# A change to a kernel

A Trainium2 kernel in raw Bass for eight cores. Each change is traced through the code before it is run; then its result is given, and at the end why.

## The inputs

The reference program's inputs, by name, type and shape, before any split over the cores:

~~~text
x: float32 [16, 128, 256]
ctx_2048: float32 [16, 128, 256]
mask_1x1x2048x2048_if1: int32 [1, 1, 256, 256]
mask_BxS2_bk0: bool [16, 128]
L0_attn_slope_rate: float32 [16, 1, 1]
L0_attn_w_qkv: float32 [6144, 256]
L0_attn_w_gate: float32 [2048, 256]
L0_attn_w_out: float32 [256, 2048]
L0_attn_norm_w: float32 [2048]
L0_xattn_wq: float32 [128, 128]
L0_xattn_bq: float32 [128]
L0_xattn_wk: float32 [128, 128]
L0_xattn_bk: float32 [128]
L0_xattn_wv: float32 [128, 128]
L0_xattn_bv: float32 [128]
L0_xattn_wo: float32 [128, 128]
L0_xattn_bo: float32 [128]
L0_ffn_gate_w: float32 [8, 256]
L0_ffn_shared_wg: float32 [352, 256]
L0_ffn_shared_wu: float32 [352, 256]
L0_ffn_shared_wd: float32 [256, 352]
L0_ffn_exp_wg: float32 [8, 176, 256]
L0_ffn_exp_wu: float32 [8, 176, 256]
L0_ffn_exp_wd: float32 [8, 256, 176]
L1_attn_Wq: float32 [256, 2048]
L1_attn_Wk: float32 [256, 1024]
L1_attn_Wv: float32 [256, 1024]
L1_attn_Wg: float32 [256, 8]
L1_attn_Wc: float32 [2048, 256]
L1_attn_bc: float32 [256]
L1_xattn_wq: float32 [256, 2048]
L1_xattn_wk: float32 [256, 512]
L1_xattn_wv: float32 [256, 512]
L1_xattn_wo: float32 [2048, 256]
L1_xattn_wk_ctx: float32 [256, 512]
L1_xattn_wv_ctx: float32 [256, 512]
L1_xattn_q_norm_w: float32 [128]
L1_xattn_k_norm_w: float32 [128]
L1_ffn_W_router: float32 [256, 8]
L1_ffn_W_gate: float32 [256, 688]
L1_ffn_W_up: float32 [256, 688]
L1_ffn_W_down: float32 [688, 256]
L1_ffn_sA_gate: float32 [256, 8]
L1_ffn_sB_gate: float32 [8, 688]
L1_ffn_sA_up: float32 [256, 8]
L1_ffn_sB_up: float32 [8, 688]
L1_ffn_sA_down: float32 [688, 8]
L1_ffn_sB_down: float32 [8, 256]
L1_ffn_A_gate: float32 [8, 256, 8]
L1_ffn_B_gate: float32 [8, 8, 688]
L1_ffn_A_up: float32 [8, 256, 8]
L1_ffn_B_up: float32 [8, 8, 688]
L1_ffn_A_down: float32 [8, 688, 8]
L1_ffn_B_down: float32 [8, 8, 256]
L1_ffn_expert_bias: float32 [8]
L2_attn_Wq: float32 [256, 32, 64]
L2_attn_bq: float32 [32, 64]
L2_attn_Wk: float32 [256, 8, 64]
L2_attn_bk: float32 [8, 64]
L2_attn_Wv: float32 [256, 8, 64]
L2_attn_bv: float32 [8, 64]
L2_attn_Wo: float32 [32, 64, 256]
L2_attn_bo: float32 [256]
L2_attn_sinks: float32 [32]
L2_ffn_A: float32 [8, 64, 256]
L2_ffn_Bw: float32 [8, 256, 64]
L2_ffn_Wg: float32 [8, 256]
L3_attn_Ws: float32 [256, 32]
L3_attn_Wa: float32 [256, 32]
L3_attn_Wo: float32 [256, 256]
L3_attn_bo: float32 [256]
L3_ffn_gate_w: float32 [16, 256]
L3_ffn_w1: float32 [16, 352, 256]
L3_ffn_w2: float32 [16, 256, 176]
L3_ffn_shared_w1: float32 [704, 256]
L3_ffn_shared_w2: float32 [256, 352]
~~~

## The kernel

This version passes the check below. Parts that the changes do not touch are left out, as marked.

~~~python
from contextlib import ExitStack
import concourse.bass as bass
import numpy as np
from concourse import mybir
F32 = mybir.dt.float32
F32R = mybir.dt.float32r
I32 = mybir.dt.int32
U8 = mybir.dt.uint8
ALU = mybir.AluOpType
ACT = mybir.ActivationFunctionType
AX = mybir.AxisListType.X
P = 128
B = 2
D = 256
KD = D // P
N = B * P
# ... lines 17 to 34 left out
class Core:
    def __init__(self, nc, ctx, dram):
# ... lines 37 to 42 left out
        self.bank = [ctx.enter_context(nc.psum_tensor(f"bank{i}", [P, 512], F32)) for i in range(8)]
# ... lines 44 to 46 left out
        self.half = self.sb("half_sb", [P, 4])
# ... lines 48 to 53 left out
        self.x_added, self.stats_done, self.mv_done, self.eps_done, self.rstd_done = (
            own("x_added"), own("norm_stats_done"), own("norm_mv_done"), own("norm_eps_done"), own("norm_rstd_done"))
# ... lines 56 to 59 left out
        self.weights_loaded = {n[2:]: own(f"weights_loaded_{n[2:]}") for n in dram if n.startswith("w_") and n != "w_L0a"}
        self.first_loaded = own("weights_loaded_L0a_first")
        self.pair_loaded = [own(f"weights_loaded_L0a_pair{r}") for r in range(HEAD_PAIRS)]
        self.ident = self.constant("ident")
        self.memory_mask = self.arena[:, MASK_AT:MASK_AT + B * P // 4]
    def sb(self, name, shape, dt=F32, ctx=None):
        return (ctx or self.ctx).enter_context(self.nc.sbuf_tensor(name, shape, dt))
    def sem(self, name):
        self.sems_used += 1
        return self.shared_sems[self.sems_used - 1]
# ... lines 70 to 74 left out
    def x_step(self, b):
        return self.x_added if b < B - 1 else self.sublayer_done
    def constant(self, name):
        lo, hi = CONST_AT[name]
        return self.const[:, lo:hi]
# ... lines 80 to 104 left out
        def carve(*shape):
            size = int(np.prod(shape))
            a = area[:, taken[0]:taken[0] + size]
            taken[0] += size
            assert taken[0] <= hi, (taken[0], hi)
            if len(shape) == 2:
                return a.rearrange("p (a b) -> p a b", a=shape[0])
            if len(shape) == 3:
                return a.rearrange("p (a b c) -> p a b c", a=shape[0], b=shape[1])
            return a
# ... lines 115 to 123 left out
HEAD_PAIRS = 8
# ... lines 125 to 128 left out
    for _ in range(count):
        core.nc.tensor.matmul(bank[:, D:D + P], core.ident, core.ident, start=True, stop=True)
def norm_of(core, n, b):
    at = core.norm_sb[:, n % 2, b, :]
# ... lines 133 to 152 left out
        stats, mv, _ = norm_of(core, n, b)
# ... lines 154 to 165 left out
    stats, mv, _ = norm_of(core, n, B - 1)
    core.nc.vector.bn_aggr(mv, stats).then_inc(core.mv_done, 1)
    for b in range(B):
        _, mv, rstd = norm_of(core, n, b)
# ... lines 170 to 174 left out
    _, _, rstd = norm_of(core, n, b)
    pool.wait_ge(core.eps_done, B * n + b + 1)
    core.nc.gpsimd.tensor_tensor(rstd, rstd, core.half[:, 0:1], ALU.pow).then_inc(core.rstd_done, 1)
def normalise(core, s, tokens=None, before_low=None):
# ... lines 179 to 213 left out
def norm_state(core, name, carve, turn_to_features=True, exact_carve=None):
# ... lines 215 to 223 left out
        self.nc, self.weights, self.width = core.nc, weights, weights.shape[1] // KD
# ... lines 225 to 232 left out
        columns = lambda part, k: exact(part[:, k * self.width:(k + 1) * self.width])
# ... lines 234 to 247 left out
    def __init__(self, core, name, chunks, routed, gated, slots, low_slots, exact_carve, low_carve=None, select_carve=None):
        self.core, self.nc, self.name = core, core.nc, name
# ... lines 250 to 264 left out
        sem = lambda n: core.sem(f"{name}_{n}")
# ... lines 266 to 298 left out
    sem = lambda name: core.sem(f"L0a_{name}")
    carve, exact_carve = core.work("L0a"), core.exact_work()
# ... lines 301 to 305 left out
    qT, kT, gate, ow, sq, z = (carve(2, N) for _ in range(6))
# ... lines 307 to 309 left out
    q_bank, k_bank, _, g_bank, s_bank, o_bank = core.bank_n[0:6]
    v_bank, y_bank = core.bank[2][:, :], core.bank[6][:, :]
# ... lines 312 to 322 left out
    qT_done, kT_done, v_done, gate_done = sem("qT_done"), sem("kT_done"), sem("v_done"), sem("gate_done")
# ... lines 324 to 373 left out
        for step in range(H + 2):
# ... lines 375 to 470 left out
        for step in range(H + 1):
# ... lines 472 to 540 left out
def channel_cross_attention(core):
# ... lines 542 to 544 left out
    SM, PT = 6, 12
# ... lines 546 to 549 left out
    SCALE = 1.0 / float(np.sqrt(np.float32(C)))
    w = core.weights("L0x")
    block = core.sublayer()
    sem = lambda name: core.sem(f"L0x_{name}")
    carve = core.work("L0x")
# ... lines 555 to 563 left out
    sm, probs, pT = carve(SM, 2 * D), carve(SM, 2 * D), carve(PT, 2 * D)
    biased, sin_part = pT, sm
# ... lines 566 to 569 left out
    peak_neg = carve(SM, 2)
    total_inv, oT = carve(2, D), carve(2, D)
    bank = core.bank
    t_bank, o_bank, s_bank = bank[0:2], bank[2:4], bank[4:8]
# ... lines 574 to 579 left out
    cos_done, sin_done, roped = sem("cos_done"), sem("sin_done"), sem("roped")
    v_made, v_done = sem("v_made"), sem("v_done")
# ... lines 582 to 584 left out
    scores_made, masked, peak_done = sem("scores_made"), sem("masked"), sem("peak_done")
    exp_done, p_turned, pT_done, o_made = sem("exp_done"), sem("p_turned"), sem("pT_done"), sem("o_made")
    inverted, oT_done, y_made = sem("inverted"), sem("oT_done"), sem("y_made")
    n_vector, _, _ = normalise(core, s, tokens=q_all)
    both = lambda a: a.rearrange("p b d -> p (b d)")
# ... lines 590 to 660 left out
        for step in range(made_at(SEQS - 1) + 6):
# ... lines 662 to 734 left out
        for step in range(UNITS + PT_LAG):
# ... lines 736 to 768 left out
        cos = core.constant("cos0").unsqueeze(1).to_broadcast([P, 2, D])
        sin = core.constant("sin0").unsqueeze(1).to_broadcast([P, 2, D])
        pair = lambda a: a.rearrange("p (b d) -> p b d", b=2)
# ... lines 772 to 783 left out
        bv = w["bv"].unsqueeze(1).to_broadcast([P, 4, P])
# ... lines 785 to 799 left out
            nc.vector.scalar_tensor_tensor(out=xb, in0=o_bank[i][:, 0:D], scalar=w["bo"], in1=xb,
                                           op0=ALU.add, op1=ALU.add).then_inc(core.x_step(i), 1)
            begin_norm(core, s["n"] + 1, dve, i)
        for step in range(made_at(SEQS - 1) + 8):
# ... lines 804 to 825 left out
def router(core, name, E, top, kind, s, gate_split, carve, exact_carve, bias=None, scale=1.0, floor=0.0, ones=0):
    nc = core.nc
    R, KEPT = E + ones, E + 8 - top
# ... lines 829 to 831 left out
    score, left, kept, share, sums = of_psum(32, E), of_psum(64, KEPT), of_psum(112, E), of_psum(144, R), core.bank[7][:, 178:178 + B]
    listed, best, total = carve(B, KEPT), carve(B, 8), carve(B)
    share_parts, shareT = exact_carve(B, P), exact_carve(N)
    assert kind == "sigmoid" or scale == 2.0 ** round(np.log2(scale))
    sem = lambda n: core.sem(f"{name}_{n}")
# ... lines 837 to 920 left out
    sem = lambda n: core.sem(f"{name}_{n}")
    carve = core.work(name)
# ... lines 923 to 930 left out
    g_bank, u_bank, c_bank, y_bank = core.bank_n[0:2], core.bank_n[2:4], core.bank_n[4:6], core.bank[6]
# ... lines 932 to 999 left out
        for step in range(chunks + LAG):
# ... lines 1001 to 1024 left out
        for step in range(chunks + 1):
# ... lines 1026 to 1078 left out
    sem = lambda n: core.sem(f"L2f_{n}")
    carve, exact_carve = core.work("L2f"), core.exact_work(2 * CH * W + 2 * KD * 8 + CH * P)
# ... lines 1081 to 1087 left out
    g_bank, y_bank = core.bank_n[0:CH], core.bank[6]
# ... lines 1089 to 1157 left out
        for _ in r_vector(dve):
# ... lines 1159 to 1177 left out
def power_attention(core):
    nc, HQ, HK, OFFSET, EPS = core.nc, 16, 8, 6.906768, 1e-6
    SCALE = 1.0 / 128 ** 0.5
# ... lines 1181 to 1187 left out
    sem = lambda n: core.sem(f"L1a_{n}")
    carve, exact_carve = core.work("L1a"), core.exact_work()
# ... lines 1190 to 1195 left out
    qT, kT, a, decay = (carve(2, N) for _ in range(4))
# ... lines 1197 to 1200 left out
    q_bank, k_bank, w_bank, s_bank = core.bank_n[0], core.bank_n[1], core.bank[1][:, N:2 * N], core.bank_n[3]
    on_bank, y_bank, v_bank = core.bank[4:6], (core.bank[2][:, :], core.bank[6][:, :]), core.bank[7][:, :]
# ... lines 1203 to 1212 left out
    k_made, v_made, q_made, kT_done, v_done, qT_done = (
        sem("k_made"), sem("v_made"), sem("q_made"), sem("kT_done"), sem("v_done"), sem("qT_done"))
# ... lines 1215 to 1218 left out
    zh_done, zl_done, y_made, x_step = sem("zh_done"), sem("zl_done"), sem("y_made"), sem("x_step")
# ... lines 1220 to 1240 left out
        for step in range(HQ + 2):
# ... lines 1242 to 1263 left out
        for step in range(HQ + 4):
# ... lines 1265 to 1359 left out
        nc.scalar.activation(soft, soft, ACT.Ln, bias=1.0).then_inc(soft_done, 1)
        round_v(0)
        for step in range(HQ + 2):
# ... lines 1363 to 1439 left out
        for step in range(HQ + 4):
# ... lines 1441 to 1480 left out
def rotary_cross_attention(core):
    nc, EPS, HD = core.nc, 1e-6, 128
    w = core.weights("L1x")
    proj = {n: w[n].rearrange("p (k n) -> p k n", k=KD) for n in ("q", "k", "v", "kc", "vc")}
    wo = w["o"].rearrange("p (h n) -> p h n", h=16)
    KINDS = ["k", "kc", "q0", "v", "vc", "q1", "q2", "q3"]
    NP, NU = 2 * len(KINDS), 16
    ROPES = [n for n in range(NP) if KINDS[n % 8][0] != "v"]
    VALUES = [n for n in range(NP) if KINDS[n % 8][0] == "v"]
    NR, NV = len(ROPES), len(VALUES)
    LEAD, LAG_T, LAG_O, LAG_Y, LAG_X = 8, 2, 3, 4, 3
    STEPS = LEAD + NU + LAG_Y
# ... lines 1493 to 1496 left out
    sem = lambda n: core.sem(f"L1x_{n}")
# ... lines 1498 to 1501 left out
    raw, cos_part, sin_part, turned_in = carve(2, 512), carve(2, 512), carve(2, 512), carve(2, 512)
    square = carve(512)
    sums = carve(2, 24)
    qT, kT, v = carve(2, 16, P), carve(2, 4, 2 * P), carve(2, 2, 512)
    sm, probs, pT, oT = s["xn"].rearrange("p (a b) d -> p a (b d)", a=2), carve(2, 512), carve(2, 512), carve(2, 256)
    peak, peak_neg, total = carve(2, 2), carve(2, 2), carve(2, 2)
# ... lines 1508 to 1510 left out
    p_bank, x_bank, s_bank, t_bank, o_bank, y_bank = (
# ... lines 1512 to 1514 left out
    piece_made, raw_done, square_done, sums_done, factor_done = (
        sem("piece_made"), sem("raw_done"), sem("square_done"), sem("sums_done"), sem("factor_done"))
    reduced, parts_done, roped, rope_turned, rope_done, v_done = (
        sem("reduced"), sem("parts_done"), sem("roped"), sem("rope_turned"), sem("rope_done"), sem("v_done"))
    added = sem("pool_added")
    scores_made, masked, peak_done, exp_done, total_inv, p_done = (
        sem("scores_made"), sem("masked"), sem("peak_done"), sem("exp_done"), sem("total_inv"), sem("p_done"))
    p_turned, pT_done, o_made, oT_done, y_made = (
# ... lines 1523 to 1530 left out
    def _(pool):
        nc.gpsimd.memset(minus_one, -1.0)
        for step in range(LEAD + NU):
            if step in ROPES:
                r, i, kind, n = ROPES.index(step), step // 8, KINDS[step % 8], step
# ... lines 1536 to 1564 left out
    def _(pe):
# ... lines 1566 to 1570 left out
        for step in range(STEPS):
            if step < NP:
                n, i, kind = step, step // 8, KINDS[step % 8]
                src = ccur if kind[-1] == "c" else xcur
# ... lines 1575 to 1611 left out
            if LEAD + LAG_O <= step < LEAD + LAG_O + NU:
# ... lines 1613 to 1618 left out
                for hh in range(2):
                    for c in range(2):
                        kv = m // 2
# ... lines 1622 to 1636 left out
    def _(act):
        context_features(core, None, act, ctx_turned, ctxT_done, core.bank[2:4])
        n_scalar(act)
        for step in range(LEAD + NU + LAG_O):
            if step in ROPES:
                n, r = step, ROPES.index(step)
                act.wait_ge(piece_made, n + 1)
                if r >= 2:
                    act.wait_ge(parts_done, r - 1)
                nc.scalar.copy(raw[:, r % 2, :], p_bank[n % 2][:, :]).then_inc(raw_done, 1)
# ... lines 1647 to 1649 left out
                nc.scalar.activation(square, raw[:, r % 2, :], ACT.Square).then_inc(square_done, 1)
            if step in VALUES:
                n, i = step, step // 8
                act.wait_ge(piece_made, n + 1)
                nc.scalar.copy(v[:, i, 0 if KINDS[n % 8] == "vc" else 1, :], p_bank[n % 2][:, :]).then_inc(v_done, 1)
            if LEAD + LAG_T <= step < LEAD + LAG_T + NU:
                u = step - LEAD - LAG_T
                act.wait_ge(p_turned, u + 1)
                nc.scalar.copy(pT[:, u % 2, :], t_bank[:, :]).then_inc(pT_done, 1)
            if LEAD <= step < LEAD + NU:
                u = step - LEAD
                i, m = u // 8, u % 8
                act.wait_ge(peak_done, u + 1)
                if u >= 2:
                    act.wait_ge(p_turned, u - 1)
                for hh in range(2):
                    h = 2 * m + hh
                    last = nc.scalar.activation(probs[:, u % 2, hh * 256:(hh + 1) * 256], sm[:, u % 2, hh * 256:(hh + 1) * 256],
                                                ACT.Exp, bias=peak_neg[:, u % 2, hh:hh + 1],
                                                scale=sums[:, i, 8 + h:9 + h], accum_out=total[:, u % 2, hh:hh + 1])
                last.then_inc(exp_done, 1)
            if LEAD + LAG_O <= step:
                u = step - LEAD - LAG_O
                act.wait_ge(o_made, u + 1)
                nc.scalar.copy(oT[:, u % 2, :], o_bank[:, 0:256]).then_inc(oT_done, 1)
    @block.vector
    def _(dve):
        n_vector(dve)
        dve.wait_ge(core.weights_loaded["L1x"], 16)
        cos, sin = core.constant("cos1"), core.constant("sin1")
# ... lines 1680 to 1686 left out
        nc.vector.tensor_copy(visible[:, 1, :], core.constant("causal_bias")).then_inc(tables_done, 1)
        dve.wait_ge(tables_done, 1)
        def add_to_x(i):
            dve.wait_ge(y_made, i + 1)
            xb = core.x[:, i, :]
            nc.vector.tensor_tensor(xb, y_bank[i][:, 0:D], xb, ALU.add).then_inc(core.x_step(i), 1)
            begin_norm(core, s["n"] + 1, dve, i)
        for step in range(LEAD + NU):
            if step - LAG_X in ROPES:
                n = step - LAG_X
                r, i, kind = ROPES.index(n), n // 8, KINDS[n % 8]
                dve.wait_ge(rope_turned, r + 1)
# ... lines 1699 to 1703 left out
                nc.vector.tensor_copy(out, heads(x_bank[:, :])).then_inc(rope_done, 1)
            if LEAD <= step:
# ... lines 1706 to 1708 left out
                if u >= 2:
                    dve.wait_ge(exp_done, u - 1)
                dve.wait_ge(factor_done, ready[(i, f"q{m // 2}")])
                for hh in range(2):
                    last = nc.vector.tensor_tensor_reduce(
                        out=sm[:, u % 2, hh * 256:(hh + 1) * 256], in0=s_bank[:, hh * 256:(hh + 1) * 256],
                        in1=visible.rearrange("p a b -> p (a b)"), scale=1.0, scalar=-3e38, op0=ALU.add, op1=ALU.max,
                        accum_out=peak[:, u % 2, hh:hh + 1])
                last.then_inc(masked, 1)
                dve.wait_ge(masked, u + 1)
                nc.vector.scalar_tensor_tensor(out=peak_neg[:, u % 2, :], in0=peak[:, u % 2, :], scalar=-1.0,
                                               in1=sums[:, i, 8 + 2 * m:10 + 2 * m], op0=ALU.mult,
                                               op1=ALU.mult).then_inc(peak_done, 1)
            if step in ROPES:
                r, i, kind = ROPES.index(step), step // 8, KINDS[step % 8]
# ... lines 1724 to 1727 left out
                if r >= 2:
                    dve.wait_ge(roped, r - 1)
                part, src = heads(cos_part[:, r % 2, :]), heads(raw[:, r % 2, :])
                if kind == "kc":
                    last = nc.vector.tensor_tensor(part, src, over(w["kn"]), ALU.mult)
                else:
# ... lines 1734 to 1736 left out
                    last = nc.vector.tensor_tensor(part[:, :, 64:128], src[:, :, 0:64], over(sw[:, 64:128]), ALU.mult)
                last.then_inc(parts_done, 1)
                dve.wait_ge(square_done, r + 1)
                nc.vector.tensor_reduce(into, heads(square), AX, ALU.add).then_inc(reduced, 1)
                dve.wait_ge(reduced, r + 1)
                if kind[0] == "k":
                    nc.vector.tensor_scalar(into, into, 1.0 / HD, EPS, ALU.mult, ALU.add).then_inc(sums_done, 1)
                else:
                    nc.vector.tensor_scalar(into, into, HD * EPS, None, ALU.add).then_inc(sums_done, 1)
            if step == LEAD + 8 + LAG_Y:
# ... lines 1747 to 1786 stand in the diff
    fours = lambda a: a.rearrange("p (m d) -> p m d", m=4)
    @block.sync
    def _(sp):
        sp.dma_start(core.memory_mask.bitcast(U8), core.dram["memory_mask"].to_broadcast([P, B * P])).then_inc(core.mask_loaded, 16)
        for what in LOADS["L2a"]:
            core.load(sp, what)
# ... lines 1793 to 1848 stand in the diff
                pe.wait_ge(p_done, u + 1)
                if u:
                    pe.wait_ge(pT_done, u)
                for e in range(2):
                    for m in range(4):
                        last = nc.tensor.transpose(t_bank[e][:, m * P:(m + 1) * P],
                                                   sm[:, u % SM, e, m * P:(m + 1) * P], core.ident)
# ... lines 1856 to 1884 stand in the diff
                u = SLOT.index(step) - LAG_T
                act.wait_ge(p_turned, u + 1)
                if u:
                    act.wait_ge(o_made, u)
# ... lines 1889 to 1905 stand in the diff
                nc.scalar.copy(oT[:, u % 2, :], o_bank[:, :]).then_inc(oT_done, 1)
        for i in range(AHEAD):
            expert.round(act, i)
    @block.vector
# ... lines 1910 to 1981 stand in the diff
        for i in range(AHEAD):
            expert.rest(dve, nc.vector, i)
        add_to_x(1)
def lora_experts(core):
    nc, CH, R = core.nc, 6, 72
    w = core.weights("L1f")
    IN, DOWN = 2 * KD * P, D + R
    W, SLOTS, ROUTES = IN + DOWN, 4, 9
    chunk_w = w["chunks"].rearrange("p (c f) -> p c f", c=CH)
    block = core.sublayer()
# ... lines 1992 to 2005 left out
    g_bank, u_bank, y_bank = core.bank_n[0:2], core.bank_n[2:4], core.bank[6]
# ... lines 2007 to 2019 left out
    def _(pool):
        def rest(c):
            pool.wait_ge(wh_done, c + 1)
            nc.gpsimd.tensor_tensor(exact(wl[:, c % SLOTS, :]), chunk_w[:, c, :], wh[:, c % SLOTS, :], ALU.subtract).then_inc(wl_done, 1)
        rest(0)
        pool.wait_ge(ah_done, 1)
        nc.gpsimd.tensor_tensor(exact(al), w["a_in"], ah, ALU.subtract).then_inc(al_done, 1)
# ... lines 2027 to 2149 left out
def token_attention(core, name):
    nc = core.nc
    own = name == "L3a"
    SCALE = 1.0 / float(np.sqrt(32)) if own else 1.0 / 16
# ... lines 2154 to 2158 left out
    sm, pT = carve(B, P), carve(B, P)
    peak, total = carve(B), carve(B)
    s_bank, v_bank, t_bank, y_bank = core.bank[0:2], core.bank[2:4], core.bank[4:6], core.bank[6:8]
# ... lines 2162 to 2171 left out
    sa_made, sa_done, v_made, v_done = sem("sa_made"), sem("sa_done"), sem("v_made"), sem("v_done")
    scores_made, masked, peak_done, peak_negated, exp_done = (
        sem("scores_made"), sem("masked"), sem("peak_done"), sem("peak_negated"), sem("exp_done"))
    inverted, p_done, p_turned, pT_done, y_made, b_added = (
# ... lines 2176 to 2220 left out
    def _(act):
# ... lines 2222 to 2229 left out
        for b in range(B):
            act.wait_ge(peak_negated, b + 1)
            nc.scalar.activation(sm[:, b, :], sm[:, b, :], ACT.Exp, bias=peak[:, b:b + 1], scale=SCALE,
                                 accum_out=total[:, b:b + 1]).then_inc(exp_done, 1)
# ... lines 2234 to 2240 left out
    def _(dve):
# ... lines 2242 to 2279 left out
        for b in range(B):
# ... lines 2281 to 2283 left out
            nc.vector.tensor_tensor(core.x[:, b, :], y_bank[b][:, 0:D], core.x[:, b, :], ALU.add).then_inc(core.x_step(b), 1)
# ... lines 2285 to 2289 left out
def column_cross_attention(core):
    nc = core.nc
    SCALE = 1.0 / 16
# ... lines 2293 to 2297 left out
    sm = carve(B, 2 * D)
    peak, total = carve(B, 2), carve(B, 2)
    s_bank, y_bank = core.bank[2:4], core.bank[4:6]
    scores_made, peak_done, peak_negated, exp_done = sem("scores_made"), sem("peak_done"), sem("peak_negated"), sem("exp_done")
    inverted, p_done, y_made = sem("inverted"), sem("p_done"), sem("y_made")
    n_vector, _, _ = normalise(core, s, tokens=xn)
    expert = core.expert_weights["L3f"]
    halves = lambda a: a.rearrange("p (h d) -> p h d", h=2)
# ... lines 2306 to 2310 left out
    def _(pe):
# ... lines 2312 to 2318 left out
        for b in range(B):
            pe.wait_ge(p_done, b + 1)
# ... lines 2321 to 2325 left out
    def _(act):
        expert.round_select(act)
        for b in range(B):
            act.wait_ge(peak_negated, b + 1)
            for half in range(2):
                part = slice(half * D, (half + 1) * D)
                last = nc.scalar.activation(sm[:, b, part], s_bank[b][:, part], ACT.Exp, bias=peak[:, b, half:half + 1],
                                            scale=SCALE, accum_out=total[:, b, half:half + 1])
            last.then_inc(exp_done, 1)
# ... lines 2335 to 2337 left out
    def _(dve):
        n_vector(dve)
        for b in range(B):
            dve.wait_ge(scores_made, b + 1)
            nc.vector.tensor_reduce(peak[:, b, :], halves(s_bank[b][:, :]), AX, ALU.max).then_inc(peak_done, 1)
            dve.wait_ge(peak_done, b + 1)
            nc.vector.tensor_scalar(peak[:, b, :], peak[:, b, :], -SCALE, None, ALU.mult).then_inc(peak_negated, 1)
        for b in range(B):
            dve.wait_ge(exp_done, b + 1)
            nc.vector.reciprocal(total[:, b, :], total[:, b, :]).then_inc(inverted, 1)
# ... lines 2348 to 2351 left out
            last.then_inc(p_done, 1)
        for b in range(B):
            dve.wait_ge(y_made, b + 1)
            nc.vector.tensor_tensor(core.x[:, b, :], y_bank[b][:, 0:D], core.x[:, b, :], ALU.add).then_inc(core.x_step(b), 1)
# ... lines 2356 to 2365 left out
def constants():
    i = np.arange(P)
    s, t = i[:, None], i[None, :]
    def rope(half, base, dim):
        return np.outer(i.astype(np.float32),
                        (1.0 / np.float32(base) ** (np.arange(0, dim, 2, dtype=np.float32) / dim)).astype(np.float32)[:half])
    parts = {
# ... lines 2373 to 2376 left out
    c, pos = i % 8, np.arange(D, dtype=np.float32)
    theta = (1.0 / np.float32(10000.0) ** (np.arange(0, 4, 2, dtype=np.float32) / 4)).astype(np.float32)
    angle = pos[None, :] * theta[c % 2][:, None]
    parts["cos0"] = np.where(c[:, None] < 4, np.cos(angle), 1.0)
    parts["sin0"] = np.where(c[:, None] < 4, np.sin(angle), 0.0)
    turn = np.zeros((P, P))
    for p in range(P):
        if p % 8 < 2:
            turn[p + 2, p] = -1.0
        elif p % 8 < 4:
            turn[p - 2, p] = 1.0
# ... lines 2388 to 2395 stand in the diff
        at_col += a.shape[1]
    return np.ascontiguousarray(np.concatenate([a.astype(np.float32) for a in parts.values()], 1))
def rows(w):
    w = np.asarray(w)
    k = -(-w.shape[0] // P)
    w = np.concatenate([w, np.zeros((k * P - w.shape[0], w.shape[1]), w.dtype)]) if k * P > w.shape[0] else w
    return w.reshape(k, P, -1).transpose(1, 0, 2).reshape(P, -1)
def on_top(w):
    w = np.asarray(w)
    return np.concatenate([w, np.zeros((P - w.shape[0], w.shape[1]), w.dtype)])
# ... lines 2406 to 2410 left out
def spread(v):
    v = np.asarray(v).reshape(1, -1)
    return np.broadcast_to(v, (P, v.shape[1]))
# ... lines 2414 to 2427 left out
def arrays_of(i):
    T = np.transpose
# ... lines 2430 to 2433 left out
    qkv = rows(T(i["L0_attn_w_qkv"])).reshape(P, KD, HEAD_PAIRS, 2, 3, P)
# ... lines 2435 to 2450 left out
    def chunked(inputs, back):
        parts = [w.transpose(0, 2, 1, 3).reshape(P, w.shape[2], -1) for w in inputs]
# ... lines 2453 to 2466 left out
    out["w_L2f"] = pack("L2f", {
        "router": rows(T(i["L2_ffn_Wg"])),
        "chunks": chunked([rows(T(i["L2_ffn_A"].reshape(-1, D))).reshape(P, KD, -1, P)],
                          rows(i["L2_ffn_Bw"].transpose(0, 2, 1).reshape(-1, D)).reshape(P, -1, D)),
        "select": twice(selector(8, 4 * P, 64))})
    wq, wk, wv = (rows(i["L1_attn_" + n]) for n in ("Wq", "Wk", "Wv"))
    qk = np.concatenate([wq.reshape(P, KD, 8, 2, P), wk.reshape(P, KD, 8, 1, P)], 3).transpose(0, 2, 3, 1, 4).reshape(P, -1)
    out["w_L1a"] = pack("L1a", {
        "qk": qk, "v": wv.reshape(P, KD, 4, 2 * P).transpose(0, 2, 1, 3).reshape(P, -1), "g": rows(i["L1_attn_Wg"]),
        "c": rows(i["L1_attn_Wc"]), "bc": spread(i["L1_attn_bc"])})
# ... lines 2477 to 2495 stand in the diff
    g = {n[7:]: v for n, v in i.items() if n.startswith("L1_ffn_")}
    hid = lambda a: rows(wide(a, f)).reshape(P, KD, 6, P)
    out["w_L1f"] = pack("L1f", {
        "router": rows(g["W_router"]), "bias": spread(g["expert_bias"]),
        "chunks": chunked([hid(g["W_gate"]), hid(g["W_up"])],
                          np.concatenate([rows(g["W_down"]).reshape(P, 6, -1), rows(rank(g["A_down"], g["sA_down"])).reshape(P, 6, -1)], 2)),
        "a_in": np.concatenate([rows(rank(g["A_gate"], g["sA_gate"])), rows(rank(g["A_up"], g["sA_up"]))], 1),
        "b_gate": on_top(wide(back(g["B_gate"], g["sB_gate"]), f)), "b_up": on_top(wide(back(g["B_up"], g["sB_up"]), f)),
        "b_down": on_top(back(g["B_down"], g["sB_down"])), "select": twice(selector(9, 72, 8))})
    both = np.concatenate([rows(i[f"L3_attn_W{n}"]).reshape(P, KD, 32) for n in "sa"], 2).reshape(P, -1)
# ... lines 2506 to 2508 left out
CORES = 8
# ... lines 2510 to 2560 left out
def kernel(**inputs):
# ... lines 2562 to 2572 left out
    parts = [r.results[c]["out_x"].reshape(P, B, D).transpose(1, 0, 2) for c in range(CORES)]
    return np.concatenate(parts, 0)
~~~

## The check

Each version is built for the chip and then run in the instruction-level simulator with its race detector on. The run must end, and the outputs must be finite and agree with the reference within bounds. A version can fail by a data race, a semaphore race, a deadlock, NaN or inf, wrong values, a read of memory that it has not written, or a refusal by the build. The simulator fills memory that was never written with NaN and refuses most reads of bytes that still belong to an earlier tile.

## Change 1, to the kernel above

~~~diff
--- before.py
+++ after.py
@@ -1747,40 +1747,38 @@
                 add_to_x(0)
         add_to_x(1)
 def sink_attention(core):
-    nc, HD = core.nc, 64
+    nc, HD, QUAD = core.nc, 64, 32
     w = core.weights("L2a")
-    proj = {n: w[n].rearrange("p (k n) -> p k n", k=KD) for n in "qkv"}
+    wq = w["q"].rearrange("p (k t n) -> p k t n", k=KD, n=D)
+    wk = w["k"].rearrange("p (k t n) -> p k t n", k=KD, n=D)
+    wv = w["v"].rearrange("p (k n) -> p k n", k=KD)
     wo = w["o"].rearrange("p (m n) -> p m n", m=16)
-    KINDS = ["k", "v", "q0", "q1", "q2", "q3"]
-    NK = len(KINDS)
-    NP, NU = 2 * NK, 8
-    ROPES = [n for n in range(NP) if KINDS[n % NK] != "v"]
-    NR = len(ROPES)
-    LAG_X = 3
-    SLOT = [6, 7, 9, 10, 12, 13, 14, 15, 16, 17, 18, 19]
+    PIECES = ["k0", "q0", "q1", "v0", "v1", "q2", "q3", "k1", "q4", "q5", "q6", "q7"]
+    NP, NU = len(PIECES), 8
+    TURNED = [p for p in PIECES if p[0] != "v"]
+    SLOT = [4, 5, 8, 9, 11, 12, 13, 14, 15, 16, 17, 18]
     LAG_T, LAG_O, LAG_Y = 2, 3, 4
-    STEPS = 20
+    STEPS = SLOT[-1] + 1
     SM = 3
+    unit = lambda u: (u % 2, u // 4, u // 2 % 2)
     block = core.sublayer()
     sem = lambda n: core.sem(f"L2a_{n}")
     carve = core.work("L2a")
     s = norm_state(core, "L2a", carve)
     xcur = core.xnT.rearrange("p k b t -> p k (b t)")
-    raw, cos_part, sin_part, turned_in = (carve(2, 512) for _ in range(4))
-    qT, kT, v = carve(2, 16, P), carve(2, 4, P), carve(2, 512)
+    even_part, odd_part = carve(2, 512), carve(2, 512)
+    qT, kT, v = carve(8, 2, N), carve(2, 2, N), carve(2, 512)
     sm, pT, oT = carve(SM, 2, 512), carve(2, 512), carve(2, 512)
-    peak, sinks, sink_part, total = carve(2, 8), carve(32), carve(2, 8), carve(2, 8)
-    p_bank, x_bank, s_bank, t_bank, o_bank, y_bank = (
-        core.bank[0], core.bank[1], core.bank[2:4], core.bank[4:6], core.bank[6], core.bank[7])
-    piece_bank = lambda n: t_bank[1] if n % 2 == 1 and n < SLOT[LAG_T] else p_bank
+    peak, peak_neg, sinks_neg, sink_part, total = carve(2, 8), carve(2, 8), carve(32), carve(2, 8), carve(2, 8)
+    first_exp = carve(8)
+    piece_bank, s_bank, t_bank, o_bank, y_bank = core.bank[0:2], core.bank[2:4], core.bank[4:6], core.bank[6], core.bank[7]
     expert = core.expert_weights["L2f"] = ExpertWeights(core, "L2f", 4, 4, False, 4, 4, core.exact_work())
     core.mask_loaded = sem("mask_loaded")
     sinks_done = sem("sinks_done")
-    piece_made, piece_done, parts_done, roped = sem("piece_made"), sem("piece_done"), sem("parts_done"), sem("roped")
-    rope_turned, rope_done = sem("rope_turned"), sem("rope_done")
+    piece_made, v_done, parts_done, roped = sem("piece_made"), sem("v_done"), sem("parts_done"), sem("roped")
     scores_made, peaks, peak_done, moved = sem("scores_made"), sem("peaks"), sem("peak_done"), sem("moved")
-    exp_done, summed, total_done, total_inv, p_done = (
-        sem("exp_done"), sem("summed"), sem("total_done"), sem("total_inv"), sem("p_done"))
+    heads_done, exp_done, sink_done, summed, total_done, total_inv, p_done = (
+        sem("heads_done"), sem("exp_done"), sem("sink_done"), sem("summed"), sem("total_done"), sem("total_inv"), sem("p_done"))
     p_turned, pT_done, o_made, oT_done, y_made, bias_added = (
         sem("p_turned"), sem("pT_done"), sem("o_made"), sem("oT_done"), sem("y_made"), sem("bias_added"))
     n_vector, n_tensor, n_scalar = normalise(core, s)
@@ -1793,56 +1791,61 @@
     @block.gpsimd
     def _(pool):
         for step in range(STEPS):
-            if step in ROPES:
-                r = ROPES.index(step)
+            if step < NP and PIECES[step][0] != "v":
+                piece = PIECES[step]
+                r = TURNED.index(piece)
                 pool.wait_ge(parts_done, r + 1)
-                if r >= 2:
-                    pool.wait_ge(rope_turned, r - 1)
-                nc.gpsimd.tensor_tensor(turned_in[:, r % 2, :], cos_part[:, r % 2, :], sin_part[:, r % 2, :],
+                out = (qT if piece[0] == "q" else kT)[:, int(piece[1]), :, :]
+                nc.gpsimd.tensor_tensor(out.rearrange("p e n -> p (e n)"), even_part[:, r % 2, :], odd_part[:, r % 2, :],
                                         ALU.add).then_inc(roped, 1)
-            if step in SLOT[:NU]:
-                u = SLOT.index(step)
+            if step in SLOT[1:NU + 1]:
+                u = SLOT.index(step) - 1
                 pool.wait_ge(total_inv, u + 1)
                 p8 = sm[:, u % SM, :, :].rearrange("p e (m d) -> p (e m) d", m=4)
                 nc.gpsimd.tensor_tensor(p8, p8, total[:, u % 2, :].unsqueeze(2).to_broadcast([P, 8, P]),
                                         ALU.mult).then_inc(p_done, 1)
     @block.tensor
     def _(pe):
+        def bank_read(n):
+            if PIECES[n][0] == "v":
+                pe.wait_ge(v_done, int(PIECES[n][1]) + 1)
+            else:
+                pe.wait_ge(parts_done, TURNED.index(PIECES[n]) + 1)
         n_tensor(pe)
         pe.wait_ge(s["features_done"], B)
         pe.wait_ge(core.weights_loaded["L2a"], 16)
         for step in range(STEPS):
             if step < NP:
-                n, i, kind = step, step // NK, KINDS[step % NK]
-                rhs = proj["q"][:, :, 512 * int(kind[1]):512 * int(kind[1]) + 512] if kind[0] == "q" else proj[kind]
-                if n >= SLOT[LAG_T]:
-                    pe.wait_ge(piece_done, n)
-                elif n >= 2:
-                    pe.wait_ge(piece_done, n - 1)
-                for k in range(KD):
-                    last = nc.tensor.matmul(piece_bank(n)[:, :], xcur[:, k, i * P:(i + 1) * P], rhs[:, k, :],
-                                            start=(k == 0), stop=(k == KD - 1))
+                n, kind, t = step, PIECES[step][0], int(PIECES[step][1])
+                bank = piece_bank[n % 2]
+                if n >= 2:
+                    bank_read(n - 2)
+                if kind == "v":
+                    for k in range(KD):
+                        last = nc.tensor.matmul(bank[:, :], xcur[:, k, t * P:(t + 1) * P], wv[:, k, :],
+                                                start=(k == 0), stop=(k == KD - 1))
+                else:
+                    weights = (wq if kind == "q" else wk)[:, :, t, :]
+                    for e in range(2):
+                        for k in range(KD):
+                            last = nc.tensor.matmul(bank[:, e * N:(e + 1) * N], weights[:, k, e * P:(e + 1) * P], xcur[:, k, :],
+                                                    start=(k == 0), stop=(k == KD - 1))
                 last.then_inc(piece_made, 1)
-            if step - LAG_X in ROPES:
-                r = ROPES.index(step - LAG_X)
-                pe.wait_ge(roped, r + 1)
-                if r:
-                    pe.wait_ge(rope_done, r)
-                for h in range(4):
-                    last = nc.tensor.transpose(x_bank[:, h * P:(h + 1) * P],
-                                               turned_in[:, r % 2, h * P:(h + 1) * P], core.ident)
-                last.then_inc(rope_turned, 1)
             if step in SLOT[:NU]:
                 u = SLOT.index(step)
-                i, a = u // 4, u % 4
-                pe.wait_ge(rope_done, ROPES.index(NK * i + 2 + a) + 1)
+                i, g, half = unit(u)
+                pe.wait_ge(roped, TURNED.index(f"q{4 * g + 2 * half + 1}") + 1)
                 if u:
+                    pe.wait_ge(heads_done, u)
                     pe.wait_ge(moved, u)
-                for m in range(4):
-                    for e in range(2):
-                        last = nc.tensor.matmul(s_bank[e][:, m * P:(m + 1) * P],
-                                                qT[e * HD:(e + 1) * HD, i, 4 * a + m, :],
-                                                kT[e * HD:(e + 1) * HD, i, a, :], start=True, stop=True)
+                for e in range(2):
+                    for m in range(2):
+                        for j in range(4):
+                            lanes, slot = slice(QUAD * j, QUAD * (j + 1)), 2 * (j // 2) + m
+                            last = nc.tensor.matmul(s_bank[j % 2][:, slot * P:(slot + 1) * P],
+                                                    qT[lanes, 4 * g + 2 * half + m, e, i * P:(i + 1) * P],
+                                                    kT[lanes, g, e, i * P:(i + 1) * P],
+                                                    start=(e == 0 and m == 0 and j < 2), stop=(e == 1), skip_group_check=True)
                 last.then_inc(scores_made, 1)
             if step in SLOT[LAG_T:LAG_T + NU]:
                 u = SLOT.index(step) - LAG_T
@@ -1856,29 +1859,31 @@
                 last.then_inc(p_turned, 1)
             if step in SLOT[LAG_O:LAG_O + NU]:
                 u = SLOT.index(step) - LAG_O
-                i, a = u // 4, u % 4
+                i, g, _ = unit(u)
                 pe.wait_ge(pT_done, u + 1)
+                pe.wait_ge(v_done, i + 1)
                 if u:
                     pe.wait_ge(oT_done, u)
-                for e in range(2):
-                    kv = 2 * a + e
-                    last = nc.tensor.matmul(o_bank[e * HD:(e + 1) * HD, :], v[:, i, kv * HD:(kv + 1) * HD],
-                                            pT[:, e, :], start=True, stop=True)
+                for j in range(4):
+                    kv, e, two = 4 * g + j, j % 2, slice(j // 2 * N, (j // 2 + 1) * N)
+                    last = nc.tensor.matmul(o_bank[e * HD:(e + 1) * HD, two], v[:, i, kv * HD:(kv + 1) * HD], pT[:, e, two],
+                                            start=True, stop=True)
                 last.then_inc(o_made, 1)
             if step in SLOT[LAG_Y:]:
                 u = SLOT.index(step) - LAG_Y
-                i, a = u // 4, u % 4
+                i, g, half = unit(u)
                 pe.wait_ge(oT_done, u + 1)
-                if a == 0 and i:
-                    pe.wait_ge(core.x_added, s["n"] + 1)
-                for m in range(4):
-                    last = nc.tensor.matmul(y_bank[:, 0:D], oT[:, u % 2, m * P:(m + 1) * P], wo[:, 4 * a + m, :],
-                                            start=(a == 0 and m == 0), stop=(a == 3 and m == 3))
-                if a == 3:
+                for c in range(4):
+                    last = nc.tensor.matmul(y_bank[:, i * D:(i + 1) * D], oT[:, u % 2, c * P:(c + 1) * P],
+                                            wo[:, 4 * (2 * g + c // 2) + 2 * half + c % 2, :],
+                                            start=(u == 0 and c == 0), stop=(u >= NU - 2 and c == 3), skip_group_check=True)
+                if u >= NU - 2:
                     last.then_inc(y_made, 1)
     @block.scalar
     def _(act):
         n_scalar(act)
+        act.wait_ge(core.weights_loaded["L2a"], 16)
+        nc.scalar.activation(first_exp, w["sinks"][:, 0:8], ACT.Exp)
         expert.round_select(act)
         for step in range(STEPS):
             if step in SLOT[LAG_T:LAG_T + NU]:
@@ -1889,17 +1894,21 @@
                 for e in range(2):
                     last = nc.scalar.copy(pT[:, e, :], t_bank[e][:, :])
                 last.then_inc(pT_done, 1)
-            if step - LAG_X in ROPES:
-                n = step - LAG_X
-                r, i, kind = ROPES.index(n), n // NK, KINDS[n % NK]
-                act.wait_ge(rope_turned, r + 1)
-                out = qT[:, i, 4 * int(kind[1]):4 * int(kind[1]) + 4, :] if kind[0] == "q" else kT[:, i, :, :]
-                nc.scalar.copy(out, fours(x_bank[:, :])).then_inc(rope_done, 1)
             if step in SLOT[:NU]:
                 u = SLOT.index(step)
+                act.wait_ge(peak_done, u + 1)
+                if u >= SM:
+                    act.wait_ge(p_turned, u - SM + 1)
+                if u >= 2:
+                    act.wait_ge(p_done, u - 1)
+                for m in range(4):
+                    last = nc.scalar.activation(sm[:, u % SM, 0, m * P:(m + 1) * P], s_bank[0][:, m * P:(m + 1) * P], ACT.Exp,
+                                                bias=peak_neg[:, u % 2, m:m + 1], scale=0.125,
+                                                accum_out=total[:, u % 2, m:m + 1])
+                last.then_inc(heads_done, 1)
                 act.wait_ge(moved, u + 1)
-                nc.scalar.activation(sink_part[:, u % 2, :], sink_part[:, u % 2, :], ACT.Exp, scale=0.125)
-                nc.scalar.activation(sm[:, u % SM, :, :], sm[:, u % SM, :, :], ACT.Exp, scale=0.125).then_inc(exp_done, 1)
+                nc.scalar.activation(sm[:, u % SM, 1, :], sm[:, u % SM, 1, :], ACT.Exp).then_inc(exp_done, 1)
+                nc.scalar.activation(sink_part[:, u % 2, :], sink_part[:, u % 2, :], ACT.Exp).then_inc(sink_done, 1)
             if step in SLOT[LAG_O:LAG_O + NU]:
                 u = SLOT.index(step) - LAG_O
                 act.wait_ge(o_made, u + 1)
@@ -1910,72 +1919,68 @@
     def _(dve):
         n_vector(dve)
         dve.wait_ge(core.weights_loaded["L2a"], 16)
-        nc.vector.tensor_scalar(sinks, w["sinks"], 8.0, None, ALU.mult).then_inc(sinks_done, 1)
+        nc.vector.tensor_scalar(sinks_neg, w["sinks"], -1.0, None, ALU.mult).then_inc(sinks_done, 1)
         dve.wait_ge(sinks_done, 1)
-        eights = lambda a: a.rearrange("p (h d) -> p h d", h=8)
+        sin_cos, cos_sin = w["rope"][:, 0:2 * N], w["rope"][:, N:3 * N]
+        twice_bank = lambda a: a.unsqueeze(1).to_broadcast([P, 2, N])
+        halves = lambda a: a.rearrange("p (e n) -> p e n", e=2)
         def add_to_x(i):
             dve.wait_ge(y_made, i + 1)
             xb = core.x[:, i, :]
             dve.wait_ge(bias_added, 1)
-            nc.vector.tensor_tensor(xb, y_bank[:, 0:D], xb, ALU.add).then_inc(core.x_step(i), 1)
+            nc.vector.tensor_tensor(xb, y_bank[:, i * D:(i + 1) * D], xb, ALU.add).then_inc(core.x_step(i), 1)
             begin_norm(core, s["n"] + 1, dve, i)
         def invert_total(u):
             dve.wait_ge(exp_done, u + 1)
-            nc.vector.tensor_reduce(total[:, u % 2, :], sm[:, u % SM, :, :].rearrange("p e (m d) -> p (e m) d", m=4),
-                                    AX, ALU.add).then_inc(summed, 1)
+            nc.vector.tensor_reduce(total[:, u % 2, 4:8], fours(sm[:, u % SM, 1, :]), AX, ALU.add).then_inc(summed, 1)
             dve.wait_ge(summed, u + 1)
+            dve.wait_ge(heads_done, u + 1)
+            dve.wait_ge(sink_done, u + 1)
             nc.vector.tensor_tensor(total[:, u % 2, :], total[:, u % 2, :], sink_part[:, u % 2, :],
                                     ALU.add).then_inc(total_done, 1)
             dve.wait_ge(total_done, u + 1)
             nc.vector.reciprocal(total[:, u % 2, :], total[:, u % 2, :]).then_inc(total_inv, 1)
         for step in range(STEPS):
             if step < NP:
-                n, i, kind = step, step // NK, KINDS[step % NK]
+                n, kind, t = step, PIECES[step][0], int(PIECES[step][1])
+                bank = piece_bank[n % 2]
                 dve.wait_ge(piece_made, n + 1)
                 if kind == "v":
-                    nc.vector.tensor_tensor(v[:, i, :], piece_bank(n)[:, :], w["bv"], ALU.add).then_inc(piece_done, 1)
+                    nc.vector.tensor_tensor(v[:, t, :], bank[:, :], w["bv"], ALU.add).then_inc(v_done, 1)
                 else:
-                    r = ROPES.index(n)
-                    bias = w["bk"] if kind == "k" else w["bq"][:, 512 * int(kind[1]):512 * int(kind[1]) + 512]
-                    nc.vector.tensor_tensor(raw[:, r % 2, :], piece_bank(n)[:, :], bias, ALU.add).then_inc(piece_done, 1)
-                    dve.wait_ge(piece_done, n + 1)
+                    r = TURNED.index(PIECES[n])
+                    at = 2 * (t if kind == "q" else 8 + t)
                     if r >= 2:
                         dve.wait_ge(roped, r - 1)
-                    cos = core.constant("cos2").unsqueeze(1)
-                    sin = core.constant("sin2").unsqueeze(1)
-                    halves = raw[:, r % 2, :].rearrange("p (a d) -> p a d", a=16)
-                    nc.vector.tensor_tensor(cos_part[:, r % 2, :].rearrange("p (a d) -> p a d", a=16), halves,
-                                            cos.to_broadcast([P, 16, 32]), ALU.mult)
-                    out, src = eights(sin_part[:, r % 2, :]), eights(raw[:, r % 2, :])
-                    nc.vector.scalar_tensor_tensor(out=out[:, :, 0:32], in0=src[:, :, 32:64], scalar=-1.0,
-                                                   in1=sin.to_broadcast([P, 8, 32]), op0=ALU.mult, op1=ALU.mult)
-                    nc.vector.tensor_tensor(out[:, :, 32:64], src[:, :, 0:32], sin.to_broadcast([P, 8, 32]),
-                                            ALU.mult).then_inc(parts_done, 1)
+                    nc.vector.scalar_tensor_tensor(out=halves(even_part[:, r % 2, :]), in0=twice_bank(bank[:, 0:N]),
+                                                   scalar=w["bqk"][:, at:at + 1], in1=halves(cos_sin),
+                                                   op0=ALU.add, op1=ALU.mult)
+                    nc.vector.scalar_tensor_tensor(out=halves(odd_part[:, r % 2, :]), in0=twice_bank(bank[:, N:2 * N]),
+                                                   scalar=w["bqk"][:, at + 1:at + 2], in1=halves(sin_cos),
+                                                   op0=ALU.add, op1=ALU.mult).then_inc(parts_done, 1)
             if step in SLOT[1:NU + 1]:
                 invert_total(SLOT.index(step) - 1)
             if step in SLOT[:NU]:
                 u = SLOT.index(step)
-                a = u % 4
                 dve.wait_ge(scores_made, u + 1)
                 for e in range(2):
                     last = nc.vector.tensor_reduce(peak[:, u % 2, 4 * e:4 * e + 4], fours(s_bank[e][:, :]), AX, ALU.max)
                 last.then_inc(peaks, 1)
                 dve.wait_ge(peaks, u + 1)
-                sink = sinks[:, 8 * a:8 * a + 8]
-                nc.vector.tensor_tensor(peak[:, u % 2, :], peak[:, u % 2, :], sink, ALU.max).then_inc(peak_done, 1)
+                eight = slice(8 * (u // 2), 8 * (u // 2) + 8)
+                nc.vector.scalar_tensor_tensor(out=peak_neg[:, u % 2, :], in0=peak[:, u % 2, :], scalar=-0.125,
+                                               in1=sinks_neg[:, eight], op0=ALU.mult, op1=ALU.min).then_inc(peak_done, 1)
                 dve.wait_ge(peak_done, u + 1)
                 if u >= SM:
                     dve.wait_ge(p_turned, u - SM + 1)
-                nc.vector.tensor_tensor(sink_part[:, u % 2, :], sink, peak[:, u % 2, :], ALU.subtract)
-                for e in range(2):
-                    last = nc.vector.tensor_tensor(fours(sm[:, u % SM, e, :]), fours(s_bank[e][:, :]),
-                                                   peak[:, u % 2, 4 * e:4 * e + 4].unsqueeze(2).to_broadcast([P, 4, P]),
-                                                   ALU.subtract)
-                last.then_inc(moved, 1)
+                nc.vector.tensor_tensor(sink_part[:, u % 2, :], peak_neg[:, u % 2, :], w["sinks"][:, eight], ALU.add)
+                nc.vector.scalar_tensor_tensor(out=fours(sm[:, u % SM, 1, :]), in0=fours(s_bank[1][:, :]), scalar=0.125,
+                                               in1=peak_neg[:, u % 2, 4:8].unsqueeze(2).to_broadcast([P, 4, P]),
+                                               op0=ALU.mult, op1=ALU.add).then_inc(moved, 1)
             if step == SLOT[3]:
                 dve.wait_ge(s["xn_done"], B)
                 nc.vector.tensor_tensor(core.x[:, :, :], core.x[:, :, :], w["bo"].unsqueeze(1).to_broadcast([P, B, D]), ALU.add).then_inc(bias_added, 1)
-            if step == SLOT[3 + LAG_Y]:
+            if step == STEPS - 1:
                 add_to_x(0)
         dve.wait_ge(core.weights_loaded["L2f"], 16)
         expert.gate.split(dve)
@@ -2388,8 +2393,6 @@
     parts["turn0"] = turn
     f1 = rope(64, 10000.0, 128)
     parts["cos1"], parts["sin1"] = np.cos(f1), np.sin(f1)
-    f2 = i[:, None].astype(np.float32) * (1.0 / np.float32(150000.0) ** (np.arange(32, dtype=np.float32) * 2.0 / 64)).astype(np.float32)
-    parts["cos2"], parts["sin2"] = np.cos(f2), np.sin(f2)
     at_col = 0
     for name, a in parts.items():
         CONST_AT[name] = (at_col, at_col + a.shape[1])
@@ -2477,19 +2480,22 @@
     out["w_L1x"] = pack("L1x", {
         **{n: rows(i["L1_xattn_" + m]) for n, m in (("q", "wq"), ("k", "wk"), ("v", "wv"), ("kc", "wk_ctx"), ("vc", "wv_ctx"), ("o", "wo"))},
         "qn": spread(i["L1_xattn_q_norm_w"]), "kn": spread(i["L1_xattn_k_norm_w"])})
-    def paired(q):
-        q = q.reshape(*q.shape[:-2], 4, 2, 4, 64)
-        q = np.swapaxes(q, -3, -2)
-        return evens_first(q).reshape(*q.shape[:-4], 2048)
-    def evens_first(q):
-        q = q.reshape(*q.shape[:-1], 32, 2)
-        return np.swapaxes(q, -1, -2).reshape(*q.shape[:-2], 64)
-    kvs = lambda k: evens_first(k).reshape(*k.shape[:-2], 512)
+    def by_pairs(q):
+        q = q.reshape(-1, 2, 4, 4, 32, 2)
+        return q.transpose(0, 1, 3, 5, 2, 4).reshape(q.shape[0], 2048)
+    keys = lambda k: k.reshape(-1, 2, 4, 32, 2).transpose(0, 1, 4, 2, 3).reshape(-1, 512)
+    of_lanes = lambda a: a.reshape(-1, P).T
+    angle = np.arange(P, dtype=np.float32)[:, None] * (
+        1.0 / np.float32(150000.0) ** (np.arange(32, dtype=np.float32) * 2.0 / 64)).astype(np.float32)
+    lanes = lambda a: np.tile(a.T.astype(np.float32), (4, B))
     o = i["L2_attn_Wo"].reshape(4, 2, 4, 64, D).transpose(0, 2, 1, 3, 4).reshape(2048, D)
     out["w_L2a"] = pack("L2a", {
-        "q": rows(paired(i["L2_attn_Wq"])), "k": rows(kvs(i["L2_attn_Wk"])), "v": rows(i["L2_attn_Wv"].reshape(D, 512)),
-        "o": rows(o), "bq": spread(paired(i["L2_attn_bq"])), "bk": spread(kvs(i["L2_attn_bk"])),
-        "bv": spread(i["L2_attn_bv"]), "bo": spread(i["L2_attn_bo"]), "sinks": spread(i["L2_attn_sinks"])})
+        "q": rows(by_pairs(i["L2_attn_Wq"].reshape(D, -1))), "k": rows(keys(i["L2_attn_Wk"].reshape(D, -1))),
+        "v": rows(i["L2_attn_Wv"].reshape(D, 512)), "o": rows(o),
+        "bqk": np.concatenate([of_lanes(by_pairs(i["L2_attn_bq"].reshape(1, -1))), of_lanes(keys(i["L2_attn_bk"].reshape(1, -1)))], 1),
+        "rope": np.concatenate([lanes(-np.sin(angle)), lanes(np.cos(angle)), lanes(np.sin(angle))], 1),
+        "bv": spread(i["L2_attn_bv"]), "bo": spread(i["L2_attn_bo"]),
+        "sinks": spread(i["L2_attn_sinks"].reshape(2, 2, 2, 2, 2).transpose(0, 3, 2, 1, 4))})
     f = 6 * P
     rank = lambda a, sh: np.concatenate([a.transpose(1, 0, 2).reshape(a.shape[1], -1), sh], 1)
     back = lambda b, sh: np.concatenate([b.reshape(-1, b.shape[2]), sh], 0)
~~~

### Trace

1. Hunks in order.
 - Header of `sink_attention`: new views `wq`, `wk`, `wv`; `PIECES`, `TURNED`, `SLOT`, `STEPS = 19`. `qT`/`kT` are now carved as `(8, 2, N)` and `(2, 2, N)`, and `even_part`, `odd_part`, `peak_neg`, `sinks_neg`, `first_exp` are new. Pieces use banks 0-1, scores 2-3, transposes 4-5, o 6, y all of 7. Semaphores `v_done`, `heads_done`, `sink_done` come; `piece_done`, `rope_turned`, `rope_done` go.
 - Pool: writes the rotated q/k directly and moves the scaling of `sm` to `SLOT[1:NU + 1]`.
 - PE: new piece, score, o and y matmuls; y is at `i * D`, with one `start`, and the `x_added` wait is gone.
 - ACT: `first_exp`, Exp of half 0 from PSUM, half 1 from `sm`, the sink Exp.
 - DVE: rotation straight from PSUM, new peaks, new `add_to_x`.
 - Constants: `cos2`/`sin2` go. Packing: `by_pairs`, `keys`, `bqk`, `rope`, reordered `sinks`.

2. Packing. `by_pairs` splits a head as 16g+4j+mm and puts columns at ((4g+mm)*2+e)*128+32j+d. Piece t=4g+mm therefore has lane 32j+d, and e selects even or odd. `keys` gives piece g the same lanes. The score line reads `qT[lanes, 4 * g + 2 * half + m, e, ...]` with `lanes` at 32j: match. `bqk` column 2t+e for q and 16+2t+e for k equals `at`: match. `rope` is [-sin, cos, sin], each 256 wide. The even product gives [xe cos, xe sin] and the odd one [-xo sin, xo cos]; the sum is the rotation. `sinks` transposed gives (g, half, e, j//2, m), so group `u // 2` and inner 4e+slot agree with `eight`. `wo` index 4*(2g+c//2)+2*half+c%2 agrees with the packing (a, mm) with a=2g+j//2. Values close.

3. Space. Four 1024-word tiles become two; `qT` stays 4096 and `kT` 1024 words; only two 16- and 8-word tiles are added beyond that. The total shrinks. Three semaphores go and three come.

4. Pieces. At n=2 (q1), bank 0 is reused after `bank_read(0)`: `parts_done` 1, incremented by the second DVE read of the bank. At n=5, `bank_read(3)` waits `v_done` 1. At n=11, `bank_read(9)` waits for q5, `parts_done` 8. The DVE operands are one PSUM input, an SBUF input and an SBUF `[P, 1]` scalar, all starting at partition 0, so legal. `even_part[r % 2]` is rewritten after `roped` r-1. Closed.

5. Can the schedule deadlock? u=0 at step 4 waits `roped` 3 (k0, q0, q1), made from pieces 0-2. u=1 at step 5 waits `heads_done` 1 and `moved` 1, which need only `scores_made` 1. The DVE's `invert_total(0)` at step 5 needs ACT's unit 0 only. Pool scales unit 0 at step 5, and PE transposes it at step 8 on `p_done` 1. u=4 at step 11 needs q5, piece 9; u=6 at step 13 needs q7, piece 11. ACT's wait for `p_done` u-1 is met at `SLOT[u-1]`. The last o is at step 17, the last y at 18, and DVE reaches `add_to_x(0)` at 18. No cycle.

6. Reuse in softmax. `sm[u % 3]`: ACT half 0 and DVE half 1 both wait `p_turned` u-2. `total[u % 2]`: ACT waits `p_done` u-1 before `accum_out`. `peak_neg[u % 2]`: the DVE's `invert_total` already waited for `heads_done` of u-2 and `sink_done`. `oT[u % 2]` is rewritten after `o_made` u+1, issued on PE behind y(u-2), and the Trainium skill's TensorE page says matmuls start and complete in program order. ACT reads `s_bank[0]` only after `peak_done`, while the DVE then reads `s_bank[1]`: different banks. PE waits for `heads_done` and `moved` before rewriting them. Closed.

7. Score accumulation. `start=(e == 0 and m == 0 and j < 2)` is the first write in each bank; it clears the whole bank's bits, other slots overwrite, and e=1 adds. Values are right. A question remains about row tiles: j=0 (rows 0-31) and j=2 (rows 64-95) both write `s_bank[0]`, 1 and 3 write `s_bank[1]`, with nothing between them. The skill's PSUM page says two TensorE writes from different row tiles into one bank and quadrant collide on the chip. Program order on one queue exists, so whether the check reports this is not settled by the printed lines. The start at row 96 is a listed tile position.

8. o: four matmuls, e by partition half, `two` by columns, each a single group with `start=True`. A later start clears bits, not data. Fine.

9. y: u=0, c=0 is the only start; u=1 (i=1) finds bits clear in columns 256-511 and overwrites. `y_made` becomes 1 at u=6 (step 17) and 2 at u=7 (step 18). Values are sound. Now the reader: `if step == STEPS - 1: add_to_x(0)` does `dve.wait_ge(y_made, i + 1)`, that is 1, then reads `y_bank[:, 0:D]`. On PE, after u=6, step 18 waits only `oT_done` 8 and issues four matmuls into `y_bank[:, D:2D]`. Are these ordered? PE does not wait for `x_added`: that wait was removed. DVE does not wait for `y_made` 2. The bytes differ, but it is the same bank 7 on all four quadrants.

10. Can timing hide it? o(7) is issued at step 17 before y(6), so ACT's copy for `oT_done` 8 runs beside y(6), and PE can go straight on to y(7) as `y_made` becomes 1. DVE has no unit work after step 15 and waits there. Its 256-column read therefore probably falls within y(7)'s four matmuls. By the PSUM page a TensorE write and a VectorE access at disjoint columns of one bank and quadrant still raise the collision. The `add_to_x(1)` read comes after `y_made` 2 and is safe.

11. Weighing. The arithmetic, packing, semaphores and slot order close. The unordered pair on bank 7, the DVE read for i=0 against PE's writes for u=7, follows from the printed waits. The row-tile writes in the score banks come earlier but share one queue, so they are less certain to be reported. Forecast: a PSUM bank conflict at the end of `sink_attention`; a pass is left only if the check compares bytes and not banks.

Verdict before the run: it fails with a data race (chance of passing: 33 in 100).

### Result

The version failed with a data race.

~~~text
PsumBankConflict: PSUM bank conflict (core 0): PE WRITE(bank2) and the earlier PE WRITE(bank2) both use PSUM bank 2, partitions 0-31, and nothing orders them: the earlier instruction is PE instruction #2131 and engine PE is only synchronized with PE instructions through #2126. PSUM collision: two Tensor Engine matmuls from different row tiles (stationary operands at SBUF partitions 0 and 64, tiling mode 32x128) write the same PSUM bank quadrant (partitions 0-127 and 0-127) without ordering. The PE array runs different row tiles of one tiling mode concurrently; on trn2 this is NRT error 1004 (PSUM_COLLISION) at 4 or more fp32 columns per matmul and silently wrong sums at 1-2 columns.
Prior Instruction I-6238 :  PE Matmult wait:S[shared14]>=3 out=[dt.float32@bank2_set:[[512, 128], [1, 128]]] in=[dt.float32@arena_set+24368:[[37167, 32], [1, 128]], dt.float32@arena_set+20272:[[37167, 32], [1, 128]]] start_tensor_calc=True stop_tensor_calc=False tile_size=(32, 128) tile_position=(0, 0) 
Current Instruction I-6240 :  PE Matmult out=[dt.float32@bank2_set+256:[[512, 128], [1, 128]]] in=[dt.float32@arena_set+2403056:[[37167, 32], [1, 128]], dt.float32@arena_set+2398960:[[37167, 32], [1, 128]]] start_tensor_calc=False stop_tensor_calc=False tile_size=(32, 128) tile_position=(64, 0) 
~~~

## Trying a fix

Step 7 named this pair: I-6238 is j=0 (row tile 0) and I-6240 is j=2 (row tile 64), both in `s_bank[0]`, bank 2; j=1 and j=3 do likewise in `s_bank[1]`. Completion must separate them. Step 9's unordered bank 7 read of `y_bank` is mended too.

~~~diff
--- before.py
+++ after.py
@@ -1839,13 +1839,16 @@
                     pe.wait_ge(heads_done, u)
                     pe.wait_ge(moved, u)
-                for e in range(2):
-                    for m in range(2):
-                        for j in range(4):
-                            lanes, slot = slice(QUAD * j, QUAD * (j + 1)), 2 * (j // 2) + m
-                            last = nc.tensor.matmul(s_bank[j % 2][:, slot * P:(slot + 1) * P],
-                                                    qT[lanes, 4 * g + 2 * half + m, e, i * P:(i + 1) * P],
-                                                    kT[lanes, g, e, i * P:(i + 1) * P],
-                                                    start=(e == 0 and m == 0 and j < 2), stop=(e == 1), skip_group_check=True)
-                last.then_inc(scores_made, 1)
+                for pair in range(2):
+                    if pair:
+                        pe.wait_ge(scores_made, 2 * u + 1)
+                    for e in range(2):
+                        for m in range(2):
+                            for j in (2 * pair, 2 * pair + 1):
+                                lanes, slot = slice(QUAD * j, QUAD * (j + 1)), 2 * pair + m
+                                last = nc.tensor.matmul(s_bank[j % 2][:, slot * P:(slot + 1) * P],
+                                                        qT[lanes, 4 * g + 2 * half + m, e, i * P:(i + 1) * P],
+                                                        kT[lanes, g, e, i * P:(i + 1) * P],
+                                                        start=(e == 0 and m == 0 and pair == 0), stop=(e == 1), skip_group_check=True)
+                    last.then_inc(scores_made, 1)
             if step in SLOT[LAG_T:LAG_T + NU]:
                 u = SLOT.index(step) - LAG_T
@@ -1926,5 +1929,5 @@
         halves = lambda a: a.rearrange("p (e n) -> p e n", e=2)
         def add_to_x(i):
-            dve.wait_ge(y_made, i + 1)
+            dve.wait_ge(y_made, B)
             xb = core.x[:, i, :]
             dve.wait_ge(bias_added, 1)
@@ -1963,5 +1966,5 @@
             if step in SLOT[:NU]:
                 u = SLOT.index(step)
-                dve.wait_ge(scores_made, u + 1)
+                dve.wait_ge(scores_made, 2 * u + 2)
                 for e in range(2):
                     last = nc.vector.tensor_reduce(peak[:, u % 2, 4 * e:4 * e + 4], fours(s_bank[e][:, :]), AX, ALU.max)
~~~

Each score bank now meets one row tile before the PE wait and the other after it. `scores_made` counts two per unit, PE waits for 2u+1 and DVE for 2u+2, with no new semaphore. The one start per bank still comes first, so the sums hold. Both y reads follow all y writes, and step 18 on PE needs nothing from `add_to_x`. A later fault in code that the first run never reached is the remaining risk. Chance of passing: 80 in 100.

The patched version passed the check.

The run confirms that the two row-tile pairs no longer conflict and that the doubled `scores_made` counts agree; the patched version was not run on a chip. The patch cures the fault. It gives up the overlap of j=0, 1 with j=2, 3, and that of the i=0 addition with the matmuls of u=7. The `y_made` wait was never tested alone, so the pass does not prove that hunk necessary.

## Why change 1 failed

The deciding rule is in the message and the Trainium skill's PSUM page: different row tiles may not write one bank quadrant at the same time, and software must order them. The TensorE page's statement that matmuls complete in program order does not supply that ordering.

The first kernel also used row tiles 0 and 64, but wrote them to `s_bank[e]`, one bank each. A chip would be harmed: with 128 columns per matmul, the PSUM page gives error 1004.

The trace in hindsight. The forecast named the right kind of failure, but rested mainly on another cause: steps 9 to 11 put it on bank 7. Step 7 did name the real pair of tiles but left it open, and the result settles that doubt.

Step 11 is misleading in "share one queue, so they are less certain to be reported": the run reported exactly that.

No run reported the bank 7 fault, a DVE read for i=0 beside PE's writes for u=7, since the first run stopped earlier; step 10's timing is a guess. The patched version does not have it, because both additions wait for `y_made` to reach 2, which comes after the last y matmul.

To carry over. When a change slices matmul operands at new start partitions, list the row tile and output bank of each matmul: two row tiles of one tiling mode need either different banks or bank quadrants, or a semaphore wait or an explicit drain that covers the earlier matmul's completion, since sharing the PE queue does not order them.
